# A change to a kernel

A Trainium2 kernel in Tile for eight cores. Each change is traced through the code before it is run; then its result is given, and at the end why.

## The inputs

From the reference program:

~~~python
kernel_name = 'mk_adaln_d2_jaxref_r8_912b45'
~~~

The reference program's inputs, by name, type and shape, before any split over the cores:

~~~text
L0_attn_x: bfloat16 [2, 2048, 128]
L0_attn_Wq: bfloat16 [128, 128]
L0_attn_Wk: bfloat16 [128, 128]
L0_attn_Wv: bfloat16 [128, 128]
L0_ffn_w_gate: bfloat16 [352, 128]
L0_ffn_w_up: bfloat16 [352, 128]
L0_ffn_w_down: bfloat16 [128, 352]
L0_c: bfloat16 [2, 128]
L0_wmod: bfloat16 [128, 768]
L1_attn_qk: bfloat16 [128, 128]
L1_attn_ov: bfloat16 [128, 128]
L1_ffn_gate_w: bfloat16 [8, 128]
L1_ffn_lb_bias: bfloat16 [8]
L1_ffn_expert_gate_w: bfloat16 [8, 64, 128]
L1_ffn_expert_up_w: bfloat16 [8, 64, 128]
L1_ffn_expert_down_w: bfloat16 [8, 128, 64]
L1_ffn_shared_gate_w: bfloat16 [128, 128]
L1_ffn_shared_up_w: bfloat16 [128, 128]
L1_ffn_shared_down_w: bfloat16 [128, 128]
L1_c: bfloat16 [2, 128]
L1_wmod: bfloat16 [128, 768]
~~~

## The kernel

This version passes the check below. Parts that the changes do not touch are left out, as marked.

~~~python
import ml_dtypes
import numpy as np
import concourse.bass as bass
from concourse import mybir
F32 = mybir.dt.float32
F32R = mybir.dt.float32r
BF = mybir.dt.bfloat16
I32 = mybir.dt.int32
U32 = mybir.dt.uint32
ALU = mybir.AluOpType
ACTF = mybir.ActivationFunctionType
AX = mybir.AxisListType
POS = {4: 0, 0: 1, 1: 2, 2: 3, 3: 4}
NEG = -1.0e30
SCALE = float(1.0 / np.sqrt(np.float32(128.0)))
def input_shard_spec():
    eight = ("core_a", "core_b", "hbm")
    return {
        "L0_ffn_w_gate": (eight, None),
        "L0_ffn_w_up": (eight, None),
    }
def _tables():
# ... lines 23 to 37 left out
def _onehot():
    oh = np.zeros((8, 512), np.float32)
    for c in range(4):
        for p in range(128):
            oh[2 * c + p // 64, c * 128 + p] = 1.0
    return oh.astype(ml_dtypes.bfloat16)
def kernel(tc, ins, outs):
    nc = tc.nc
    out = outs[0]
    V, G, A, T, S = nc.vector, nc.gpsimd, nc.scalar, nc.tensor, nc.sync
# ... lines 48 to 52 left out
    with tc.sbuf_pool(name="const", bufs=1) as cp:
        def ct(shape, dt, name):
            return cp.tile(shape, dt, name=name)
# ... lines 56 to 58 left out
        idp = ct([128, 2, 128], BF, "idp")
        idb = idp[:, 0, :]
        ones = ct([128, 128], F32, "ones")
        mh = ct([128, 4], F32, "mh")
        negc = ct([8, 1], F32, "negc")
        good = ct([128, 9], F32, "good")
        onesr = ct([1, 1], BF, "onesr")
        iT = ct([128, 8, 128], BF, "iT")
        iX = ct([1, 128], F32, "iX")
        mT = [ct([128, 8, 128], BF, f"mT{l}") for l in range(2)]
        mX = ct([1, 128], BF, "mX")
        mcol = ct([128, 12], F32, "mcol")
# ... lines 71 to 86 left out
        gwT = ct([128, 8], F32, "gwT")
        lb32 = ct([1, 8], F32, "lb32")
        lbB = ct([128, 8], F32, "lbB")
        ohb = ct([8, 512], BF, "ohb")
        qko = ct([128, 2, 128], BF, "qko")
        HK = [ct([128, 8, 256], BF, f"HK{s}") for s in range(2)]
        HV = [ct([128, 8, 260], BF, f"HV{s}") for s in range(2)]
        hks = [ct([128, 256], BF, f"hks{s}") for s in range(2)]
        hvs = [ct([128, 260], BF, f"hvs{s}") for s in range(2)]
        wmall = ct([128, 8, 17], F32, "wmall")
        Yall = [ct([128, 8, 128], BF, f"Y{k}") for k in range(4)]
        flag = ct([1, 1], I32, "flag")
        def body(safe, cc, wp, pp):
            sfx = "s" if safe else ""
            deep = "n3 n4 rz".split()
            def wt(shape, dt, name, bufs=None):
                bufs = bufs or (3 if name in deep else None)
                return wp.tile(shape, dt, name=name + sfx, tag=name, **({"bufs": bufs} if bufs else {}))
            def bank(tag, dt=F32):
                w = 512 if dt == F32 else 1024
                sh = [128, 2, w] if tag == "gu" else [128, w]
                return pp.tile(sh, dt, name=tag + sfx, tag=tag, bufs=2)
            semi = iter(cc.sems)
            def bcast(dst, src):
                sem = next(semi)
                inc = cc.remote_dma_broadcast_einops(dst[:], src, remote_sem=sem, repeat="R p f -> S p R f")
                cc.wait_inc(sem, inc, acquire=[dst[:]])
            def lnstats(src, n, nm):
                mv = wt([128, 2, 2], F32, f"mv{nm}")[:, 0:n]
                for k in range(n):
                    st = wt([128, 6], F32, f"st{nm}", bufs=4)
                    V.bn_stats(st[:], src(k))
                    V.bn_aggr(mv[:, k, :], st[:])
                rs = wt([128, 2], F32, f"rs{nm}")[:, 0:n]
                V.tensor_scalar(rs[:], mv[:, :, 1], 1e-5, None, ALU.add)
                G.tensor_tensor(rs[:], rs[:], mh[:, 0:n], ALU.pow)
                return mv, rs
            x1 = x2 = x3 = wt([128, 4, 128], F32, "xr", bufs=1)
            two_k = lambda: wt([128, 512], F32, "t2k", bufs=4)
            act = wt([128, 5, 512], BF, "act", bufs=1)
            zall = wt([128, 8], F32, "zall", bufs=1)
            def quant_steps(src, rows, nb, dst, tag, tail=None, exact=False, cap=None, E=None):
                E = E or V
                mk = lambda nm, w, dt=F32: wt([128, w // nb * (cap or nb)], dt, nm + tag,
                                              bufs=1 if exact or tag == "g" or tag == "h" and nm in ("qe", "qc", "qt") else None)[:, 0:w]
                am = mk("qam", nb)
                V.tensor_reduce(am[:rows, :], src, AX.X, ALU.max, apply_absolute_value=True)
                yield
                sc = mk("qsc", nb)
                iv = mk("qiv", nb)
                if not exact:
                    V.tensor_scalar(sc[:rows, :], am[:rows, :], 1.0 / 6.0, 1e-12, ALU.mult, ALU.max)
                    yield
                    V.reciprocal(iv[:rows, :], sc[:rows, :])
                    yield
                else:
                    a, r, s = am[:rows, :], mk("qrr", nb)[:rows, :], sc[:rows, :]
                    V.tensor_scalar(s, a, 1.0 / 6.0, None, ALU.mult)
                    yield
                    for last in (False, True):
                        V.scalar_tensor_tensor(r, s, -4.0, a, ALU.mult, ALU.add)
                        yield
                        V.scalar_tensor_tensor(r, s, -2.0, r, ALU.mult, ALU.add)
                        yield
                        if not last:
                            V.scalar_tensor_tensor(s, r, 1.0 / 6.0, s, ALU.mult, ALU.add)
                            yield
                    V.tensor_scalar(s, s, 1e-12, None, ALU.max)
                    yield
                    V.scalar_tensor_tensor(r, s, float(2.0 ** -22), r, ALU.mult, ALU.is_lt)
                    yield
                    V.tensor_scalar(r, r, float(2.0 ** -20), float(1.0 - 2.0 ** -21), ALU.mult, ALU.add)
                    yield
                    V.reciprocal(iv[:rows, :], s)
# ... lines 161 to 163 left out
                v3 = lambda t: t[:rows, :].rearrange("p (n j) -> p n j", j=16)
                bcs = lambda t: t[:rows, :].unsqueeze(2).to_broadcast([rows, nb, 16])
                four = len(dst.shape) == 4
                sp = (lambda v: v.rearrange("p (b n) j -> p b n j", b=2)) if four else (lambda v: v)
                xn = mk("qxn", nb * 16)
# ... lines 169 to 176 left out
                yield
                E.tensor_tensor(t[:rows, :], xn[:rows, :], c[:rows, :], ALU.add)
                yield
                E.tensor_tensor(t[:rows, :], t[:rows, :], c[:rows, :], ALU.subtract)
# ... lines 181 to 184 left out
            def prep_a(att):
# ... lines 186 to 198 left out
                V.memset(idf[:], 1.0)
                V.memset(mh[:], -0.5)
                V.memset(negc[:], NEG)
                V.memset(onesr[:], 1.0)
# ... lines 203 to 240 left out
                for o in range(2):
                    V.tensor_copy(idp[:, 1, :].rearrange("p (i two) -> p i two", two=2)[:, :, o],
                                  idf[:].rearrange("p (i two) -> p i two", two=2)[:, :, 1 - o])
                pc = bank("av", BF)
                T.transpose(pc[:, 0:4], c01[:], idp[0:4, 0, 0:4])
                cT = wt([128, 4], F32, "cT", bufs=1)
# ... lines 247 to 254 left out
                ln[0] = lnstats(lambda b: xo[:, b, :], 2, "0")
                V.scalar_tensor_tensor(sl[:], sl[:], 1.0, cT[:], ALU.add, ALU.mult)
                slh = wt([128, 2, 4], BF, "slh", bufs=1)
                V.tensor_copy(slh[:, 0, :], sl[:])
# ... lines 259 to 262 left out
                def wtr(i):
                    pw = bank("st")
                    w = 256 if i < 2 else 128
                    T.matmul(pw[:, 0:w], lhsT=wqkv[:, i, :], rhs=flat3(idp[:])[:, 0:w], start=True, stop=True)
                    A.copy(wT[:, i, 0:w], pw[:, 0:w])
                def modcols(ns, eng=None):
                    pcol = bank("av")
                    for n in ns:
                        l, m = cols[n]
# ... lines 272 to 274 left out
                    for n in ns:
# ... lines 276 to 278 left out
                        elif n % 2:
                            V.tensor_scalar(mcol[:, 2 * n:2 * n + 2], pcol[:, 2 * n:2 * n + 2], 1.0, None, ALU.add)
                        else:
                            V.tensor_copy(mcol[:, 2 * n:2 * n + 2], pcol[:, 2 * n:2 * n + 2])
                wtr(1)
                modcols((0, 1))
                def norm(s):
                    mv, rs = ln[s]
                    pn = (bank("st"), bank("av"))
                    for b in range(2):
                        k = 2 * s + b
                        V.tensor_scalar(n1[:, k, :], xo[:, k, :], mv[:, b, 0:1], rs[:, b:b + 1], ALU.subtract, ALU.mult)
                        T.transpose(pn[b][:, 0:128], n1[:, k, :], idf[:])
                    return pn
                def hpart(s, pn):
                    for i in range(2):
                        for b, dst in ((i, hh), (1 - i, h32)):
                            k, p_, sc, bi = 2 * s + b, pn[b][:, 0:128], mcol[:, 2 + b:3 + b], mcol[:, b:b + 1]
                            if dst is hh:
                                A.activation(hh[:, k, :], p_, ACTF.Identity, scale=sc, bias=bi)
                            else:
                                V.tensor_scalar(h32[:, k, :], p_, sc, bi, ALU.mult, ALU.add)
                    V.tensor_tensor(hl[:, 2 * s:2 * s + 2, :], h32[:, 2 * s:2 * s + 2, :], hh[:, 2 * s:2 * s + 2, :], ALU.subtract)
                cs = tab[:, 0:512].rearrange("p (c s d) -> p c s d", c=2, s=2)
                def rot_mm(s, wi):
                    hhs, hls = flat3(hh[:, 2 * s:2 * s + 2, :]), flat3(hl[:, 2 * s:2 * s + 2, :])
                    pk = bank("gu")[:, 0, :]
                    for rhs, first in ((hhs, True), (hls, False)):
                        for o in range(2):
                            T.matmul(pk[:, 256 * o:256 * o + 256], lhsT=wT[:, wi, 128 * o:128 * o + 128], rhs=rhs,
                                     start=(first and o == 0), stop=(not first and o == 1))
                    return pk
                def rot(s, pk, dst, gap=lambda: None):
                    t = two_k()[:].rearrange("p (c b d) -> p c b d", c=2, b=2)
                    V.tensor_tensor(t, pk.rearrange("p (c b d) -> p c b d", c=2, b=2),
                                    cs[:, :, s, :].unsqueeze(2).to_broadcast([128, 2, 2, 128]), ALU.mult)
                    kr = wt([128, 2, 128], F32, "kr")
                    V.tensor_tensor(kr[:], t[:, 0], t[:, 1], ALU.add)
                    A.copy(dst[:, :, 0, :], kr[:])
                    gap()
                    V.tensor_tensor(dst[:, :, 1, :], kr[:], dst[:, :, 0, :], ALU.subtract)
                def v_mm(s):
                    pv = bank("st")
                    for b in range(2):
                        k = 2 * s + b
                        T.matmul(pv[:, 128 * b:128 * b + 128], lhsT=hh[:, k, :], rhs=wT[:, 2, 0:128], start=True, stop=False)
                        T.matmul(pv[:, 128 * b:128 * b + 128], lhsT=hl[:, k, :], rhs=wT[:, 2, 0:128], start=False, stop=True)
                    return pv
                def vpart(s, pv):
                    V.tensor_tensor(Vs[s][:, :, 0:128], pv[:, 0:256].rearrange("p (b d) -> p b d", b=2), bcg[:, :, 0, :], ALU.mult)
                def clampg(dst, src_ps):
                    sg, ab = (two_k()[:].rearrange("p (b m d) -> p b m d", b=2, m=2) for _ in range(2))
                    A.activation(ab, src_ps, ACTF.Abs, scale=2.0)
                    V.tensor_scalar(sg, src_ps, 0.0, 0.5, ALU.is_ge, ALU.subtract)
                    V.scalar_tensor_tensor(dst, ab, 0.5, sg, ALU.max, ALU.mult)
# ... lines 334 to 339 left out
                def fill(g, n):
                    for _ in range(n):
                        next(g, None)
# ... lines 343 to 347 left out
                G.tensor_scalar(mX[:], iX[:], tab[0:1, 512:513], NEG, ALU.is_lt, ALU.mult)
                G.tensor_copy(slb, slh[:].rearrange("p a b -> p (a b)").unsqueeze(2).to_broadcast([128, 8, 128]))
                pk0 = rot_mm(0, 1)
                pn1 = norm(1)
                fill(qgu, 2)
                rot(0, pk0, Ks[0], lambda: fill(qgu, 2))
                bcast(Kall[0], Ks[0][:].rearrange("p b a d -> p (b a d)"))
                pb = bank("gu")
                for b in range(2):
                    for h in range(2):
# ... lines 358 to 365 left out
                modcols((2, 3, 4, 5), A)
                pb1 = bank("av")
                for b in range(2):
                    for q, m in ((0, 2), (1, 5)):
# ... lines 370 to 378 left out
                def ewtr(g0):
                    gn = min(4, 15 - g0)
                    pt = bank("av", BF)
                    for j in range(gn):
                        i = g0 + j
                        src = egu[:, i, :] if i < 10 else edn[:, i - 10, :]
                        T.transpose(pt[:, 128 * j:128 * j + 128], src, idb)
                    if g0 == 12:
                        T.transpose(pt[:, 384:392], gtw[:], idp[0:8, 0, 0:8])
                        A.copy(gwT[:], pt[:, 384:392])
                        plb = bank("av")
                        T.matmul(plb[:, 0:8], lhsT=ones[0:1, :], rhs=lb32[:], start=True, stop=True)
                        A.copy(lbB[:], plb[:, 0:8])
# ... lines 392 to 394 left out
                pk1 = rot_mm(1, 1)
                rot(0, pq0, Qs[0], lambda: V.tensor_scalar(mT[0][:], iT[:], tab[:, 512:513], NEG, ALU.is_lt, ALU.mult))
                ewtr(4)
                A.copy(bcs_[:, :, 0, :], pb4[:, :, 1, :])
                A.activation(bcs_[:, :, 1, :], pb4[:, :, 2, :], ACTF.Identity, bias=ones[:, 0:1])
                pv1 = v_mm(1)
                rot(1, pk1, Ks[1], lambda: fill(qgu, 2))
                V.tensor_copy(kx[:], Ks[1][:].rearrange("p b a d -> p (b a) d")[:, :, 0])
                bcast(Kx, kx[:])
                bcast(Kall[1], Ks[1][:].rearrange("p b a d -> p (b a d)"))
                G.tensor_tensor(bc1f, bc1f, ab1, ALU.mult)
                vpart(1, pv1)
                ewtr(8)
                bcast(Vx, flat3(Vs[1][0:1]))
                bcast(Vall[1], flat3(Vs[1][:]))
                pq1 = rot_mm(1, 0)
                fill(qdn, 1)
                for _ in range(30):
                    fill(qgu, 1)
                    fill(qdn, 1 if len(done_gu) < 9 else 0)
                    done_gu.append(0)
                ewtr(12)
                att(0, 0, 2)
                att(0, 1, 2)
                pwq = bank("st")
                T.transpose(pwq[:, 0:88], wguq[:], idf[0:88, 0:88])
                rot(1, pq1, Qs[1])
                V.tensor_copy(wsend[:], pwq[:, 0:88])
                bcast(wall, wsend[:])
                att(0, 0)
                att(0, 1)
                return wdnq, lambda n: fill(qdn, n)
            def prep_b(wdnq):
                pwq = bank("av")
                for c in range(3):
                    T.transpose(pwq[:, 128 * c:128 * c + 128], wdnq[:, 128 * c:128 * c + 128], idf[:])
                A.copy(wd[:].rearrange("p c d -> p (c d)"), pwq[:, 0:384])
            def attention(l, k, resid, dst):
                s, b = k // 2, k % 2
                if l == 0:
                    Qh, Ql = Qs[s][:, b, 0, :], Qs[s][:, b, 1, :]
                    Kh = lambda g, R: Kall[g][:, R, 256 * b:256 * b + 128]
                    Kl = lambda g, R: Kall[g][:, R, 256 * b + 128:256 * b + 256]
                    Vf = lambda g, R: Vall[g][:, R, 130 * b:130 * b + 130]
                else:
                    Qh = q1[:, k, :]
                    Kh = lambda g, R: HK[g][:, R, 128 * b:128 * b + 128]
                    Vf = lambda g, R: HV[g][:, R, 130 * b:130 * b + 130]
                nch = 2 * (s + 1)
                extra = l == 0 and s == 0
                nmb = None
                if safe:
                    mx = wt([128, 8], F32, "mx")
                    for ch in range(nch):
                        g, hf = ch // 2, ch % 2
                        ps = bank("av")
                        for r in range(4):
                            R = 4 * hf + r
                            o = ps[:, 128 * r:128 * r + 128]
                            if g == s:
                                T.matmul(o, lhsT=idb, rhs=mQ[l][:, R, :], start=True, stop=False)
                            T.matmul(o, lhsT=Qh, rhs=Kh(g, R), start=g != s, stop=True)
                        V.tensor_reduce(mx[:, ch:ch + 1], ps[:], AX.X, ALU.max)
                    n = nch
                    if extra:
                        ps = bank("av")
                        T.matmul(ps[:, 0:1], lhsT=idb, rhs=mXc[:], start=True, stop=False)
                        T.matmul(ps[:, 0:1], lhsT=Qh, rhs=Kx[:, 0, 2 * b:2 * b + 1], start=False, stop=True)
                        V.tensor_copy(mx[:, n:n + 1], ps[:, 0:1])
                        n += 1
                    nm = wt([128, 1], F32, "nm")
                    V.tensor_reduce(nm[:], mx[:, 0:n], AX.X, ALU.max, negate=True)
                    nmb = wt([128, 128], BF, "nmb")
                    V.tensor_copy(nmb[:], nm[:].to_broadcast([128, 128]))
                PDT = F32R if l == 0 else BF
                steps = [(ch // 2, ch % 2) for ch in range(nch)]
                if extra:
                    steps.append(None)
                acc = []
                def scores(n):
                    ps = bank("st")
                    if steps[n] is None:
                        o = ps[0:1, 0:128]
                        T.matmul(o, lhsT=onesr[:], rhs=mX[:], start=True, stop=False)
                        if safe:
                            T.matmul(o, lhsT=nmb[:, 0:1], rhs=idb, start=False, stop=False)
                        T.matmul(o, lhsT=Kx[:, 0, 2 * b:2 * b + 1], rhs=Qh, start=False, stop=False)
                        T.matmul(o, lhsT=Kx[:, 0, 2 * b:2 * b + 1], rhs=Ql, start=False, stop=False)
                        T.matmul(o, lhsT=Kx[:, 0, 2 * b + 1:2 * b + 2], rhs=Qh, start=False, stop=True)
                        P = wt([1, 128], PDT, "Px")
# ... lines 485 to 487 left out
                    if g == s:
                        T.matmul(ps[:], lhsT=idb, rhs=mT[l][:, 4 * hf:4 * hf + 4, :].rearrange("p r d -> p (r d)"),
                                 start=True, stop=False)
                    for r in range(4):
                        R = 4 * hf + r
                        o = ps[:, 128 * r:128 * r + 128]
                        first = g != s
                        last = g != s or r == 3
                        if safe:
                            T.matmul(o, lhsT=nmb[:], rhs=idb, start=first, stop=False)
                            first = False
                        T.matmul(o, lhsT=Kh(g, R), rhs=Qh, start=first, stop=(l == 1 and last))
# ... lines 500 to 502 left out
                    P = wt([128, 512], PDT, f"P{l}", bufs=3 - l)
                    A.activation(P[:], ps[:], ACTF.Exp, scale=SCALE)
                    return P
                def values(n, P):
                    first_, last_ = n == 0, n == len(steps) - 1
                    if first_:
                        acc.append(bank("av"))
                    av = acc[0]
                    if steps[n] is None:
                        T.matmul(av[:, 0:130], lhsT=P[:], rhs=Vx[:, 0, 130 * b:130 * b + 130], start=first_, stop=last_)
                    else:
                        g, hf = steps[n]
                        for r in range(4):
                            T.matmul(av[:, 0:130], lhsT=P[:, 128 * r:128 * r + 128], rhs=Vf(g, 4 * hf + r),
                                     start=(first_ and r == 0), stop=(last_ and r == 3))
                    if last_:
                        z = zall[:, 4 * l + k:4 * l + k + 1]
                        rz = wt([128, 1], F32, "rz")
                        V.reciprocal(rz[:], av[:, 128:129])
                        V.tensor_copy(z, av[:, 128:129])
                        V.scalar_tensor_tensor(dst, av[:, 0:128], rz[:], resid, ALU.mult, ALU.add)
                for n in range(len(steps)):
                    P = scores(n)
                    if pend:
                        pend.pop()()
                    pend.append(lambda n=n, P=P: values(n, P))
                    yield
            def ffn(ks):
                n, s, k0 = len(ks), ks[0] // 2, ks[0]
                b0 = k0 % 2
                xs = lambda t: t[:, k0:k0 + n, :]
                w = 352 * n
                mv = wt([128, 2, 2], F32, "mv1")
                rs = wt([128, 2], F32, "rs1")
                h2 = wt([128, 2, 128], F32, "h2")
                for i in range(n):
                    st = wt([128, 6], F32, "st1", bufs=4)
                    V.bn_stats(st[:], x1[:, k0 + i, :])
                    V.bn_aggr(mv[:, i, :], st[:])
                    if i < n - 1:
                        V.scalar_tensor_tensor(h2[:, i, :], x1[:, k0 + i, :], mv[:, i, 0:1], bcs_[:, b0 + i, 1, :], ALU.subtract, ALU.mult)
                        yield
                V.tensor_scalar(rs[:, 0:n], mv[:, 0:n, 1], 1e-5, None, ALU.add)
                G.tensor_tensor(rs[:, 0:n], rs[:, 0:n], mh[:, 0:n], ALU.pow)
                i = n - 1
                V.scalar_tensor_tensor(h2[:, i, :], x1[:, k0 + i, :], mv[:, i, 0:1], bcs_[:, b0 + i, 1, :], ALU.subtract, ALU.mult)
                yield
                for i in range(n):
                    V.scalar_tensor_tensor(h2[:, i, :], h2[:, i, :], rs[:, i:i + 1], bcs_[:, b0 + i, 0, :], ALU.mult, ALU.add)
                yield
                hq = wt([128, 2, 128], F32, "hq")
                for _ in quant_steps(blk(flat3(h2[:, 0:n])), 128, 8 * n, blk(flat3(hq[:, 0:n])), "h", cap=16):
                    yield
                pt = bank("av")
                for i in range(n):
                    T.transpose(pt[:, 128 * i:128 * i + 128], hq[:, i, :], idf[:])
                hqT = wt([128, 2, 128], F32R, "hqT")
                A.copy(flat3(hqT[:, 0:n]), pt[:, 0:128 * n])
                yield
                tg = wt([128, 2, 352], F32, "tg", bufs=1)[:, 0:n]
                if n == 2:
                    pg, pu = bank("gu"), bank("gu")
                else:
                    both = bank("gu")
                    pg, pu = both[:, 0:1, :], both[:, 1:2, :]
                for i in range(n):
                    T.matmul(pg[:, i, 0:352].rearrange("p (r j) -> p r j", j=44), lhsT=hqT[:, i, :], rhs=wall[:, :, 0:44], start=True, stop=True)
                for i in range(n):
                    T.matmul(pu[:, i, 0:352].rearrange("p (r j) -> p r j", j=44), lhsT=hqT[:, i, :], rhs=wall[:, :, 44:88], start=True, stop=True)
                for i in range(n):
                    A.activation(tg[:, i, :], pg[:, i, 0:352], ACTF.Tanh, scale=0.5)
                yield
                hd = wt([128, 2, 352], F32, "hd")[:, 0:n]
                V.scalar_tensor_tensor(tg, tg, 1.0, pg[:, :, 0:352], ALU.add, ALU.mult)
                yield
                V.scalar_tensor_tensor(hd, tg, 0.5, pu[:, :, 0:352], ALU.mult, ALU.mult)
                yield
                if n == 2:
# ... lines 581 to 585 left out
                hdT = wt([128, 2, 3, 128], F32R, "hdT", bufs=1)
                po = bank("av")
                for i in range(n):
                    pt = bank("st")
                    for c in range(3):
                        T.transpose(pt[:, 128 * c:128 * c + 128], hdq[s][:, b0 + i, 128 * c:128 * c + 128], idf[:])
# ... lines 592 to 598 left out
                V.tensor_tensor(tmp, po[:, 0:128 * n].rearrange("p (b d) -> p b d", b=n), bcg[:, b0:b0 + n, 1, :], ALU.mult)
                V.tensor_tensor(xs(x2), tmp, xs(x1), ALU.add)
                yield
            q1 = wt([128, 4, 128], BF, "q1", bufs=1)
            pend = []
            def l1pre(ks, last=True):
                n, s, k0 = len(ks), ks[0] // 2, ks[0]
                b0 = k0 % 2
                w = 128 * n
                mv, rs = lnstats(lambda i: x2[:, k0 + i, :], n, "2")
                yield
                pt = bank("av")
                for i in range(n):
                    n3 = wt([128, 128], F32, "n3")
                    V.tensor_scalar(n3[:], x2[:, k0 + i, :], mv[:, i, 0:1], rs[:, i:i + 1], ALU.subtract, ALU.mult)
                    T.transpose(pt[:, 128 * i:128 * i + 128], n3[:], idf[:])
                yield
# ... lines 616 to 620 left out
                if last:
                    bcast(HK[s], hks[s][:])
                pq = bank("gu")[:, 0, :]
                for i in range(n):
                    T.matmul(pq[:, 256 + 128 * i:384 + 128 * i], lhsT=hs[:, 128 * i:128 * i + 128], rhs=qko[:, 1, :], start=True, stop=True)
                T.matmul(pq[:, 0:w], lhsT=qko[:, 0, :], rhs=hs, start=True, stop=True)
                yield
                V.tensor_tensor(hvs[s][:].rearrange("p (b d) -> p b d", b=2)[:, b0:b0 + n, 0:128],
                                pq[:, 256:256 + w].rearrange("p (b d) -> p b d", b=n), bc1[:, b0:b0 + n, 0, :], ALU.mult)
                if last:
                    bcast(HV[s], hvs[s][:])
                A.copy(flat3(q1[:, k0:k0 + n, :]), pq[:, 0:w])
                yield
            sts = [None] * 2
            sh = [128, 2, 8]
            class Moe:
                def __init__(self, s):
                    self.s = s
                    self.groups = {}
                    self.ln = {}
                    self.n4 = {}
                def stats(self, i):
                    self.ln[i] = lnstats(lambda b: x3[:, 2 * self.s + i, :], 1, "3")
                def norm(self, i):
                    mv, rs = self.ln[i]
                    self.n4[i] = wt([128, 128], F32, "n4", bufs=4)
                    V.tensor_scalar(self.n4[i][:], x3[:, 2 * self.s + i, :], mv[:, 0, 0:1], rs[:, 0:1], ALU.subtract, ALU.mult)
                def trans(self, *tiles):
                    if not tiles[0]:
                        self.hT32 = wt([128, 2, 128], F32, "hT32")
                        self.hTb = wt([128, 2, 128], BF, "hTb")
                        self.w = bank("st" if self.s else "av")
                    for i in tiles:
                        T.transpose(self.w[:, 128 * i:128 * i + 128], self.n4[i][:], idf[:])
                    for i in tiles:
                        A.activation(self.hT32[:, i, :], self.w[:, 128 * i:128 * i + 128], ACTF.Identity,
                                     scale=mcol[:, 10 + i:11 + i], bias=mcol[:, 8 + i:9 + i])
                        G.tensor_copy(self.hTb[:, i, :], self.hT32[:, i, :])
                def logits(self, i):
                    T.matmul(self.w[:, 256 + 8 * i:264 + 8 * i], lhsT=self.hT32[:, i, :], rhs=gwT[:], start=True, stop=True)
                def gates(self, *cs_):
                    pgu = bank("gu")[:] if len(cs_) == 2 else (spare[0] if self.s else bank("st"))[:].unsqueeze(1)
                    self.groups[cs_[0]] = cs_, pgu
                    for i, c in enumerate(cs_):
                        T.matmul(pgu[:, i, 0:256], lhsT=ew[:, 5 + c, :], rhs=flat3(self.hTb[:]), start=True, stop=True)
                        T.matmul(pgu[:, i, 256:512], lhsT=ew[:, c, :], rhs=flat3(self.hTb[:]), start=True, stop=c == 4)
                def mask(self, c0):
                    cs_, pgu = self.groups[c0]
                    for i, c in enumerate(cs_):
                        if c < 4:
                            T.matmul(pgu[:, i, 256:512], lhsT=ohb[:, 128 * c:128 * c + 128], rhs=self.sT[:], start=False, stop=True)
                    self.tg = tg = two_k()[:].rearrange("p (i d) -> p i d", i=2)[:, 0:len(cs_), :]
                    self.groups[c0] = cs_, pgu, tg
                    A.activation(tg, pgu[:, :, 256:512], ACTF.Tanh, scale=0.5)
                def prod(self, c0):
                    cs_, pgu, tg = self.groups[c0]
                    V.scalar_tensor_tensor(tg, tg, 1.0, pgu[:, :, 256:512], ALU.add, ALU.mult)
                    yield
                    V.tensor_tensor(act[:, POS[c0]:POS[c0] + len(cs_), 256 * self.s:256 * self.s + 256], tg, pgu[:, :, 0:256], ALU.mult)
                    yield
                def copy_up(self, c0):
                    cs_, pgu, tg = self.groups[c0]
                    up = wt([128, 2, 352], F32, "hd")[:, 0:len(cs_), 0:256]
                    A.copy(up, pgu[:, :, 0:256])
                    self.groups[c0] = cs_, pgu, tg, up
                def prod_split(self, c0):
                    cs_, pgu, tg, up = self.groups[c0]
                    V.scalar_tensor_tensor(tg, tg, 1.0, pgu[:, :, 256:512], ALU.add, ALU.mult)
                    G.tensor_tensor(act[:, POS[c0]:POS[c0] + len(cs_), 256 * self.s:256 * self.s + 256], tg, up, ALU.mult)
                def top2(self):
                    self.lg = lg = wt(sh, F32, "lg")
                    V.tensor_tensor(lg[:], self.w[:, 256:272].rearrange("p (k e) -> p k e", e=8),
                                    lbB[:].unsqueeze(1).to_broadcast(sh), ALU.add)
                    self.ex = wt(sh, F32, "ex")
                    A.activation(self.ex[:], lg[:], ACTF.Exp, scale=-1.0)
                    yield
                    top = wt(sh, F32, "eq")
                    for i in range(2):
                        V.max(top[:, i, :], lg[:, i, :])
                        yield
                    self.st = sts[self.s] = wt([128, 2, 16], F32, "stt")
                    V.tensor_tensor(self.st[:, :, 8:16], lg[:], top[:, :, 1:2].to_broadcast(sh), ALU.is_ge)
                    yield
                def sig(self):
                    ex = self.ex
                    for _ in range(2):
                        yield
                    V.tensor_scalar(ex[:], ex[:], 1e37, 1.0, ALU.min, ALU.add)
                    yield
                    V.reciprocal(ex[:], ex[:])
                    yield
                def weights(self):
                    ex, st = self.ex, self.st
                    V.tensor_tensor(ex[:], ex[:], st[:, :, 8:16], ALU.mult)
                    yield
                    den = wt([128, 2], F32, "den")
                    V.tensor_reduce(den[:], ex[:], AX.X, ALU.add)
                    yield
                    V.tensor_scalar(den[:], den[:], 1e-8, None, ALU.add)
                    yield
                    V.reciprocal(den[:], den[:])
                    yield
                    V.tensor_tensor(st[:, :, 0:8], ex[:], den[:].unsqueeze(2).to_broadcast(sh), ALU.mult)
                    yield
                def selT(self):
                    for b in range(2):
                        T.transpose(self.w[0:8, 128 * b:128 * b + 128], self.st[:, b, 8:16], idf[:])
                    self.sT = wt([8, 256], BF, "selT")
                    A.activation(self.sT[:], self.w[0:8, 0:256], ACTF.Identity, scale=-NEG, bias=negc[:])
            def goods():
                V.tensor_scalar(good[:, 0:8], zall[:], 1e20, None, ALU.is_le)
                V.scalar_tensor_tensor(good[:, 0:8], zall[:], 1e-25, good[:, 0:8], ALU.is_ge, ALU.mult)
                V.tensor_reduce(good[:, 8:9], good[:, 0:8], AX.X, ALU.add)
            pws, spare = [], []
            def warm(n):
                for _ in range(n):
                    T.matmul(spare[0][:], lhsT=idb, rhs=mT[0][:, 0:4, :].rearrange("p r d -> p (r d)"), start=True, stop=True)
            def sums(s):
                if s == 0:
                    pws.append(bank("av"))
                    T.matmul(pws[0][:, 16:17], lhsT=ones[:], rhs=good[:, 8:9], start=True, stop=True)
                both = wt([128, 16], F32, "both")
                V.tensor_tensor(both[:], sts[s][:, 0, :], sts[s][:, 1, :], ALU.add)
                T.matmul(pws[0][:, 0:16], lhsT=ones[:], rhs=both[:], start=s == 0, stop=s == 1)
                if s == 1:
                    wms = wt([128, 17], F32, "wms")
                    A.copy(wms[:], pws[0][:, 0:17])
                    bcast(wmall, wms[:])
            def run(*gs):
                live = list(gs)
                while live:
                    live = [g for g in live if next(g, 0) != 0]
            dws = wt([128, 5, 128], BF, "dws", bufs=1)
            def scaled():
                wtot = wt([128, 17], F32, "wtot", bufs=1)
                V.tensor_reduce(wtot[:], wmall[:].rearrange("p r c -> p c r"), AX.X, ALU.add)
                V.tensor_scalar(wtot[:, 8:16], wtot[:, 8:16], 1.0, 2.0, ALU.max, ALU.mult)
                V.reciprocal(wtot[:, 8:16], wtot[:, 8:16])
                V.tensor_tensor(wtot[:, 0:8], wtot[:, 0:8], wtot[:, 8:16], ALU.mult)
                for e in range(8):
                    pr_ = slice(64 * (e % 2), 64 * (e % 2) + 64)
                    o, w, sc = dws[pr_, e // 2, :], ew[pr_, 10 + e // 2, :], wtot[pr_, e:e + 1]
                    if e in (1, 5, 7):
                        A.mul(o, w, sc)
                    else:
                        (G if e == 3 else V).tensor_scalar(o, w, sc, None, ALU.mult)
                if not safe:
                    V.tensor_scalar(flag[:], wtot[0:1, 16:17], 8191.5, None, ALU.is_lt)
            def down(s, po):
                for b in range(2):
                    k = 2 * s + b
                    for j, c in enumerate((4, 0, 1, 2, 3)):
                        T.matmul(po[:, 128 * b:128 * b + 128], lhsT=act[:, POS[c], 128 * k:128 * k + 128], rhs=dws[:, c, :],
                                 start=(j == 0), stop=(j == 4))
                return po
            def result(s, po):
                tmp = wt([128, 2, 128], F32, "otmp")
                V.tensor_tensor(tmp[:], po[:, 0:256].rearrange("p (b d) -> p b d", b=2), bc1[:, :, 1, :], ALU.mult)
                ys = wt([128, 2, 128], BF, "ys")
                V.tensor_tensor(ys[:], tmp[:], x3[:, 2 * s:2 * s + 2, :], ALU.add)
                for b in range(2):
                    bcast(Yall[2 * s + b], ys[:, b, :])
                    (S if b else A).dma_start(out=out[b].rearrange("(s p r) d -> s p r d", s=2, p=128, r=8)[s],
                                              in_=Yall[2 * s + b][:])
            mQ, mXc = None, None
            if safe:
                iQ = wt([128, 8, 128], F32, "iQ", bufs=1)
                G.iota(iQ[:], pattern=[[-1, 8], [-8, 128]], base=0, channel_multiplier=8, allow_small_or_imprecise_dtypes=True)
# ... lines 789 to 795 left out
            ET = mybir.EngineType
            with tc.manual_schedule(engines={ET.PE, ET.Pool}):
                gens = {}
                def att(l, k, n=99):
                    if (l, k) not in gens:
                        src, dst = (xo, x1) if l == 0 else (x2, x3)
                        gens[l, k] = attention(l, k, src[:, k, :], dst[:, k, :])
                    step(gens[l, k], n)
                def step(g, n=1):
                    for _ in range(n):
                        if next(g, 0) == 0:
                            break
                def flush():
                    while pend:
                        pend.pop()()
                f0, fa, fb = ffn((0, 1)), ffn((2,)), ffn((3,))
                l0, la, lb = l1pre((0, 1)), l1pre((2,)), l1pre((3,), False)
                if not safe:
                    with tc.manual_schedule(engines={ET.PE, ET.DVE, ET.Activation, ET.Pool}):
                        wdnq, quant_down = prep_a(att)
                with tc.manual_schedule(engines={ET.DVE}):
# ... lines 817 to 819 left out
                    step(f0, 2)
                    if not safe:
                        V.tensor_scalar(mT[1][:], iT[:], tab[:, 513:514], NEG, ALU.is_lt, ALU.mult)
                    step(f0, 10)
                    att(0, 2, 3)
                    att(0, 3, 1)
                    step(fa)
                    if not safe:
                        quant_down(3)
                    step(f0)
                    att(0, 3, 1)
                    step(f0)
                    step(fa, 5)
                    if not safe:
                        quant_down(30)
                    step(f0)
                    step(fa, 2)
                    step(f0)
                    step(fa, 3)
                    step(f0)
                    att(0, 3)
                    flush()
                    if not safe:
                        prep_b(wdnq)
                    step(fa)
                    step(fa)
                    step(fb)
                    step(f0, 3)
                    step(fb, 7)
                    step(f0, 3)
                    step(fb, 3)
                    step(fa, 2)
                    step(f0, 1)
                    step(fa, 3)
                    step(f0)
                    step(fb)
                    step(fb)
                    step(f0)
                    step(f0)
                    step(fa)
                    step(fb, 8)
                    step(fa, 3)
                    step(fb, 3)
                    step(fa, 2)
                    step(fb)
                    step(fb)
                    step(fa)
                    step(fa)
                    step(f0)
                    step(l0)
                    step(fb)
                    step(lb)
                    step(l0)
                    step(fa)
                    step(la)
                    step(l0)
                    step(lb)
                    step(l0)
                    step(la)
                    step(lb)
                    att(1, 0, 1)
                    step(la)
                    step(lb)
                    step(la)
                m0, m1 = Moe(0), Moe(1)
                with tc.manual_schedule(engines={ET.DVE, ET.Activation}):
                    att(1, 0)
                    att(1, 1)
                    m0.stats(0)
                    att(1, 2, 1)
                    m0.stats(1)
                    m0.norm(0)
                    m0.norm(1)
                    att(1, 2)
                    att(1, 3, 1)
                    m0.trans(0, 1)
                    m1.stats(0)
                    att(1, 3, 1)
                    m0.logits(0)
                    m0.logits(1)
                    run(m0.top2(), m0.sig())
                    m1.norm(0)
                    run(m0.weights())
                    V.tensor_scalar(dws[:, 4, :], ew[:, 14, :], 0.5, None, ALU.mult)
                    att(1, 3)
                    m0.gates(4, 0)
                    flush()
                    m0.selT()
                    m1.trans(0)
                    m1.stats(1)
                    goods()
                    m0.gates(1, 2)
                    m0.gates(3)
                    m0.mask(4)
                    m0.mask(1)
                    m1.logits(0)
                    m0.mask(3)
                    sums(0)
                    spare.append(bank("av"))
                    m1.norm(1)
                    m1.trans(1)
                    m0.copy_up(1)
                    warm(3)
                    m1.logits(1)
                    run(m0.prod(4))
                    m0.prod_split(1)
                    p3 = m0.prod(3)
                    t = m1.top2()
                    next(t)
                    next(p3)
                    run(t, m1.sig())
                    m1.gates(4)
                    m1.gates(0, 1)
                    m1.gates(2, 3)
                    m1.selT()
                    run(m1.weights())
                    m1.mask(4)
                    m1.mask(0)
                    sums(1)
                    m1.mask(2)
                    po0 = bank("av")
                    spare[0] = po0
                    warm(2)
                    m1.copy_up(2)
                    p4 = m1.prod(4)
                    next(p4)
                    run(p3)
                    run(p4)
                    p = m1.prod(0)
                    next(p)
                    scaled()
                    m1.prod_split(2)
                    po0 = down(0, po0)
                    run(p)
                    result(0, po0)
                    result(1, down(1, bank("av")))
        with tc.sbuf_pool(name="work", bufs=2) as wp, tc.psum_pool(name="ps", bufs=1) as pp:
            with tc.collective(replica_groups=group, sems=16,
                               shared_outs=[t[:] for t in [wall, wmall, Kx, Vx] + Kall + Vall + HK + HV + Yall]) as cc:
                body(False, cc, wp, pp)
        redo = nc.values_load(flag[0:1, 0:1], min_val=0, max_val=1)
        with tc.If(redo > 0):
            with tc.sbuf_pool(name="works", bufs=2) as wp, tc.psum_pool(name="pss", bufs=1) as pp:
                with tc.collective(replica_groups=group, sems=9,
                                   shared_outs=[t[:] for t in [wmall] + HK + HV + Yall]) as cc:
                    body(True, cc, wp, pp)
~~~

## The check

Each version is built for the chip and then run in the instruction-level simulator with its race detector on. The run must end, and the outputs must be finite and agree with the reference within bounds. A version can fail by a data race, a semaphore race, a deadlock, NaN or inf, wrong values, a read of memory that it has not written, or a refusal by the build. The simulator fills memory that was never written with NaN and refuses most reads of bytes that still belong to an earlier tile. Tile gives a tile its slot at its first write; tiles of one tag take their slots in the order in which the code first writes them, while other ready work may be reordered; a deadlock over slots is found when the kernel is built.

## Change 1, to the kernel above

~~~diff
--- before.py
+++ after.py
@@ -118,8 +118,7 @@
                     V.bn_stats(st[:], src(k))
                     V.bn_aggr(mv[:, k, :], st[:])
                 rs = wt([128, 2], F32, f"rs{nm}")[:, 0:n]
-                V.tensor_scalar(rs[:], mv[:, :, 1], 1e-5, None, ALU.add)
-                G.tensor_tensor(rs[:], rs[:], mh[:, 0:n], ALU.pow)
+                G.tensor_scalar(rs[:], mv[:, :, 1], 1e-5, -0.5, ALU.add, ALU.pow)
                 return mv, rs
             x1 = x2 = x3 = wt([128, 4, 128], F32, "xr", bufs=1)
             two_k = lambda: wt([128, 512], F32, "t2k", bufs=4)
@@ -542,8 +541,7 @@
                     if i < n - 1:
                         V.scalar_tensor_tensor(h2[:, i, :], x1[:, k0 + i, :], mv[:, i, 0:1], bcs_[:, b0 + i, 1, :], ALU.subtract, ALU.mult)
                         yield
-                V.tensor_scalar(rs[:, 0:n], mv[:, 0:n, 1], 1e-5, None, ALU.add)
-                G.tensor_tensor(rs[:, 0:n], rs[:, 0:n], mh[:, 0:n], ALU.pow)
+                G.tensor_scalar(rs[:, 0:n], mv[:, 0:n, 1], 1e-5, -0.5, ALU.add, ALU.pow)
                 i = n - 1
                 V.scalar_tensor_tensor(h2[:, i, :], x1[:, k0 + i, :], mv[:, i, 0:1], bcs_[:, b0 + i, 1, :], ALU.subtract, ALU.mult)
                 yield
~~~

### Trace

1. The hunks.
 - Hunk 1, `lnstats`: `V.tensor_scalar(rs, mv[:, :, 1], 1e-5, None, ALU.add)` and the `G.tensor_tensor` with `mh` become one `G.tensor_scalar(rs, mv[:, :, 1], 1e-5, -0.5, ALU.add, ALU.pow)`. It touches tags `mv0/rs0`, `mv2/rs2`, `mv3/rs3`, and the read of `mh[:, 0:n]` goes.
 - Hunk 2, `ffn`: the same replacement on `rs[:, 0:n]` and `mv[:, 0:n, 1]`, tags `mv1/rs1`.
 No PSUM bank, explicit semaphore or tile shape changes.

2. Is the operand memory legal for GpSimd? `mv` is `wt([128, 2, 2], F32, ...)` and `rs` is `wt([128, 2], F32, ...)`; both come from `wp`, opened with `tc.sbuf_pool(name="work", bufs=2)`. Both lie in SBUF, so the Trainium skill's PSUM page, which bars GpSimd from PSUM, is not touched. Dim 0 covers 128 partitions from 0; the source has a step of two fp32 elements, 8 bytes.

3. Do the shapes agree? In `lnstats`, `mv` is sliced to `[:, 0:n]`, so `mv[:, :, 1]` is [128, n], and `rs` is [128, n]. With n = 2 (calls "0" and the first "2") both are [128, 2]; with n = 1 (call "3", and l1pre of one tile) both are [128, 1]. In `ffn`, `f0` gives [128, 2], `fa` and `fb` give [128, 1]. The shapes match in every trip.

4. Is the value the same? Before: (var + 1e-5), then raised to `mh`, filled by `V.memset(mh[:], -0.5)`. After: op0 adds 1e-5, op1 raises to the immediate -0.5. With order op0 then op1, as in `V.tensor_scalar(sc, am, 1.0/6.0, 1e-12, ALU.mult, ALU.max)`, the result is (var + 1e-5)^-0.5, not var + (1e-5)^-0.5. The base is a variance plus a positive number, so no NaN arises from a negative base. Swapped scalars are ruled out by the argument order.

5. Can GpSimd execute this instruction? `G.tensor_scalar(mX[:], iX[:], tab[0:1, 512:513], NEG, ALU.is_lt, ALU.mult)` shows a two-op tensor_scalar on this engine, and the removed lines show `ALU.pow` on it in tensor_tensor form. The combination, pow as second op with an immediate, appears on no printed line, and the Trainium skill does not say which ALU ops each GpSimd instruction accepts. That leaves a residual risk of a refusal; each half is exercised separately and no printed line contradicts the combination.

6. Who writes the bytes that are read? `V.bn_aggr(mv[:, k, :], st[:])` writes mean and variance for each k. For n = 2, k = 0 and 1 are both done before the new line; for n = 1, only k = 0 is written and only index 0 is read. In `ffn` the loop writes `mv[:, i, :]` for all i < n before the new line. No unwritten element is read.

7. Is the DVE-to-Pool edge still made? Before, Pool waited on the V add; that wait goes with it. The new instruction reads `mv` directly, so the tracked RAW on `mv` puts its wait on `bn_aggr`. The later V readers of `rs`, such as `norm` and `V.scalar_tensor_tensor(h2..., rs[:, i:i + 1], ...)`, depend on the Pool write. Pool also becomes a reader of `mv`, so release of that slot covers it. No same-engine Pool chain is added: the source comes from V.

8. Does the first write of `rs` moving to Pool make a slot cycle? Tag `rs1` has two slots and takes f0, fa, fb. `step(f0, 2)` writes f0's tile; `step(f0, 10)` passes its `rs` readers before fa starts, and fb starts later. fb therefore reuses a slot whose readers were issued earlier on V. For `rs3`: m0.stats(0), m0.stats(1), both norms, then m1.stats(0) reuses slot 0; m1.norm(0) follows, and m1.stats(1) reuses slot 1, read out by m0.norm(1). For `rs2`: l0 then lb; la, the third, starts after l0's second step, which holds its normalisation. Every reused slot's readers precede the new writer in code, so each wait points backwards.

9. Does Pool order introduce a cycle? Pool is under `manual_schedule`, and the new instruction stands exactly where the old Pool instruction stood. Its requirements are `bn_aggr` and the slot release, both earlier in code. No forward wait results.

10. Does losing `mh` hurt? Its memset remains, and the printed reads of it are gone. The 16-byte tile stays allocated in `const`, so no space grows. In the safe body, which skips `prep_a`, the exponent is now an immediate and needs no earlier write.

11. The forecast: the riskiest new access is Pool's direct read of `mv[:, :, 1]`, closed by the earlier `V.bn_aggr` on each used index and the tracked dependency. The remaining doubt is the operand form of step 5, a build refusal if it occurs. The printed lines favour a pass.

Verdict before the run: it passes the check (chance of passing: 70 in 100).

### Result

The version was refused by the build.

~~~text
AssertionError: tensor_scalar on nc.gpsimd: op0=add and op1=pow must each be one of bypass, add, subtract, mult, max, min, is_equal, is_gt, is_ge, is_le, is_lt, the Pool engine's TENSOR_SCALAR op set (neuron-cc: NCC_IXCG966 "Instruction engine check failed (Pool)"; a bit-vector op pair is a Vector-engine-only form there, NCC_IBIR766). not_equal and the bit-vector ops run on nc.vector.tensor_scalar; divide, pow, mod and abs_max on neither engine's tensor_scalar
~~~

## Trying a fix

Step 5 left this open: in both hunks' `G.tensor_scalar`, op0=add is in Pool's set, but op1=pow is refused on Pool and Vector alike. The repair needs `tensor_scalar` without pow; adding on Pool and restoring its `tensor_tensor` pow with `mh` keeps Vector out of the step.

~~~diff
--- before.py
+++ after.py
@@ -119,5 +119,6 @@
                     V.bn_aggr(mv[:, k, :], st[:])
                 rs = wt([128, 2], F32, f"rs{nm}")[:, 0:n]
-                G.tensor_scalar(rs[:], mv[:, :, 1], 1e-5, -0.5, ALU.add, ALU.pow)
+                G.tensor_scalar(rs[:], mv[:, :, 1], 1e-5, None, ALU.add)
+                G.tensor_tensor(rs[:], rs[:], mh[:, 0:n], ALU.pow)
                 return mv, rs
             x1 = x2 = x3 = wt([128, 4, 128], F32, "xr", bufs=1)
@@ -542,5 +543,6 @@
                         V.scalar_tensor_tensor(h2[:, i, :], x1[:, k0 + i, :], mv[:, i, 0:1], bcs_[:, b0 + i, 1, :], ALU.subtract, ALU.mult)
                         yield
-                G.tensor_scalar(rs[:, 0:n], mv[:, 0:n, 1], 1e-5, -0.5, ALU.add, ALU.pow)
+                G.tensor_scalar(rs[:, 0:n], mv[:, 0:n, 1], 1e-5, None, ALU.add)
+                G.tensor_tensor(rs[:, 0:n], rs[:, 0:n], mh[:, 0:n], ALU.pow)
                 i = n - 1
                 V.scalar_tensor_tensor(h2[:, i, :], x1[:, k0 + i, :], mv[:, i, 0:1], bcs_[:, b0 + i, 1, :], ALU.subtract, ALU.mult)
~~~

Add is in the listed Pool set, a second scalar of None already stands in `scaled` for e == 3, and the `tensor_tensor` pow built before the change. Both Pool instructions cover the same 128 partitions, and the dependency through `rs` is tracked. `mh` is filled in `prep_a` of the first body, as before. The new risk is Pool's direct read of `mv` and its first write of `rs`; every wait points to earlier code, so a pass is likely. Chance of passing: 92 in 100.

The patched version passed the check.

The run confirms that the build accepts an `add` in Pool's `tensor_scalar` and the `pow` in its `tensor_tensor`, and that the check passes, though not on a chip. The patch cures the fault for the check. It gives up the single instruction and the immediate exponent, so `mh` is read again, but keeps Pool's direct read of `mv`. Both printed places are mended; neither hunk was tested alone.

## Why change 1 failed

The rule that decides comes from the build's message: Pool's `tensor_scalar` has an op set of its own, so what another Pool instruction accepts does not count. Before the change, Vector's `tensor_scalar` did only the add, and the power was taken in Pool's `tensor_tensor` with its exponent in `mh`. Shapes, values and dependencies play no part.

On a chip. The build refuses this version, so no program exists and nothing reaches a chip.

The trace in hindsight. Step 5 went wrong. It found the exact question and kept a residual risk of a refusal, but took two separately used halves as grounds for a legal whole: "each half is exercised separately". An op accepted by one instruction is not thereby accepted by another. The printed two-op case uses only `ALU.is_lt, ALU.mult`, so it said nothing of `pow`. Step 11 repeated the error: it said that the printed lines "favour a pass", though none of them shows `pow` in a `tensor_scalar`.

The printed code gave a hint, though not proof. The passing kernel keeps a constant tile `mh`, `V.memset(mh[:], -0.5)`, whose only printed reads are the two `pow` lines. That is the shape of code written around a missing immediate form. Step 10 treated the tile only as something harmless to lose.

The separate add on Vector was no such hint. The patched version does that add on Pool and passes, so the limit lay in `pow` alone, and half of what the change set out to do was open.

To carry over. When a change gives a GpSimd `tensor_scalar` a new op, in either place, check it against the Pool `TENSOR_SCALAR` op set; its use in another instruction on the same engine does not show that it is allowed. `pow` is allowed in neither GpSimd's nor Vector's `tensor_scalar`.
